# A change to a kernel

A Trainium2 kernel in raw Bass. Each change is traced through the code before it is run; then its result is given, and at the end why.

## The inputs

From the reference program:

~~~python
kernel_name = 'mk_adaln_ffn_d2_seqx_r8_b6a31a'
~~~

The reference program's inputs, by name, type and shape:

~~~text
x: float32 [8, 128, 128]
cond_1024: float32 [8, 128]
L0_cond_Wx: float32 [128, 128]
L0_cond_Wh: float32 [128, 128]
L0_cond_b: float32 [128]
L0_ffn_Wg: float32 [16, 128]
L0_ffn_W1: float32 [16, 128, 128]
L0_ffn_b1: float32 [16, 128]
L0_ffn_W2: float32 [16, 128, 128]
L0_ffn_b2: float32 [16, 128]
L0_ffn_W3: float32 [16, 128, 128]
L0_ffn_b3: float32 [16, 128]
L1_cond_weight: float32 [128, 128]
L1_ffn_W1: float32 [512, 128]
L1_ffn_b1: float32 [512]
L1_ffn_W2: float32 [128, 512]
L1_ffn_b2: float32 [128]
~~~

## The kernel

This version passes the check below. Parts that the changes do not touch are left out, as marked.

~~~python
from contextlib import ExitStack
import concourse.bass as bass
from concourse import mybir
ALU = mybir.AluOpType
ACT = mybir.ActivationFunctionType
AX_X = mybir.AxisListType.X
F32 = mybir.dt.float32
F32R = mybir.dt.float32r
BF16 = mybir.dt.bfloat16
P = 128
BATCH = 8
STEPS = 128
TOKENS = BATCH * STEPS
TILES = TOKENS // P
STEPS_PER_TILE = P // BATCH
BANK = 512
EXPERTS = 16
GROUPS = 4
TOP_GROUPS = 2
TOP_EXPERTS = 4
ROUTE_SCALE = 2.5
QB = 127.0
HIDDEN = 512
HB = HIDDEN // P
# ... lines 25 to 70 stand in the diff
        if kind == "W":
            return n // EXPERTS in ready_weights
# ... lines 73 to 84 stand in the diff
            if first + n - 1 == i:
# ... lines 86 to 124 stand in the diff
def bank_of(kind, i):
    if kind in ("SCORES", "WT", "Q"):
        return M
    if kind in ("X", "HP"):
        return R1 if i == TILES - 1 else R0
    return R1 if i == TILES - 1 else M
def bank_uses():
    count, place = [0, 0, 0], {}
    for kind, i in SCHEDULE:
        if kind in ("SCORES", "WT", "X", "Q", "HP", "T2", "OUT"):
            b = bank_of(kind, i)
# ... lines 136 to 139 left out
def adaln_ffn(nc, x_nat, xT, h0T, Wx, Wh, bh, WgT, W1T, W3T, W2T, b1T, b3T, b2e,
              condT, Wc, F1T, F2T, fb1, fb2, we_dram, out):
    with ExitStack() as ctx:
        def sb(name, shape, dt=F32):
            return ctx.enter_context(nc.sbuf_tensor(name, shape, dt))
        def psum(name):
            return ctx.enter_context(nc.psum_tensor(name, [P, BANK], F32))
        def sem(name):
            return ctx.enter_context(nc.semaphore(name))
        xT_sb = sb("xT_sb", [P, TOKENS])
        xn_sb = None
        h0_sb = sb("h0_sb", [P, BATCH])
        wx_sb, wh_sb = sb("wx_sb", [P, P]), sb("wh_sb", [P, P])
        bh_sb = sb("bh_sb", [1, P])
        ones_row = sb("ones_row", [1, BANK])
        hs = sb("hs", [P, TOKENS])
        hs_hi, hs_lo = sb("hs_hi", [P, TOKENS], F32R), sb("hs_lo", [P, TOKENS], F32R)
        w1_sb, w3_sb = sb("w1_sb", [P, EXPERTS * P]), sb("w3_sb", [P, EXPERTS * P])
        w2_sb = sb("w2_sb", [P, EXPERTS * P])
        w1_hi, w1_lo = sb("w1_hi", [P, EXPERTS * P], F32R), sb("w1_lo", [P, EXPERTS * P], F32R)
        w3_hi, w3_lo = sb("w3_hi", [P, EXPERTS * P], F32R), sb("w3_lo", [P, EXPERTS * P], F32R)
        b1_sb, b1_half, b3_sb = sb("b1_sb", [P, EXPERTS]), sb("b1_half", [P, EXPERTS]), sb("b3_sb", [P, EXPERTS])
        b2e_sb = sb("b2e_sb", [EXPERTS, P])
        wg_sb = sb("wg_sb", [P, EXPERTS])
        gate_t = sb("gate_t", [P, 4, 256])
        hid = sb("hid", [P, H_RING, 256])
        we_bc = sb("we_bc", [P, 2, EXPERTS, 256])
# ... lines 167 to 182 stand in the diff
        wc_sb, wc2 = sb("wc_sb", [P, P]), sb("wc2", [P, P])
        neg_half, d_sum, dT = sb("neg_half", [P, BATCH]), sb("d_sum", [P, BATCH]), sb("dT", [P, BATCH])
        dT_rep = sb("dT_rep", [P, P])
# ... lines 186 to 221 stand in the diff
        def wait_filled(eng, kind, i):
            b, n = USES[(kind, i)]
            eng.wait_ge(filled[b], n + 1)
        def wait_free(eng, kind, i):
            b, n = USES[(kind, i)]
            if n:
                eng.wait_ge(freed[b], n)
# ... lines 229 to 234 stand in the diff
            first, n = CHUNKS[c]
            return slice(first * P, (first + n) * P)
        def expert_cols(e):
            return slice(e * P, (e + 1) * P)
# ... lines 239 to 248 stand in the diff
            sp.dma_start(f2_sb[:], F2T).then_inc(l1_in, 16)
            sp.dma_start(w2_sb[:], W2T).then_inc(gate_in, 16)
            for kind, n in SCHEDULE:
                if kind == "WB":
                    first, k = CHUNKS[n]
                    cols = chunk_cols(n)
                    wait_read(sp, "WT", first + k - 1)
                    sp.dma_start(we_dram[:, cols], weT[:, cols]).then_inc(we_stored, 16)
                    sp.wait_ge(we_stored, 16 * (n + 1))
                    if n >= 2:
                        sp.wait_ge(hid_weighted, EXPERTS * (n - 1))
                    for q in range(4):
                        sp.dma_start(we_bc[:, n % 2, 4 * q:4 * q + 4, 0:k * P],
                                     we_dram[4 * q:4 * q + 4, cols].rearrange("(o e) t -> o e t", o=1)
                                     .broadcast_to([P, 4, k * P])).then_inc(we_loaded[n % 2], 16)
                if kind == "OUT":
                    wait_read(sp, "OUT", n)
                    sp.dma_start(out[n], out_sb[:, n, :]).then_inc(stored, 16)
            sp.wait_ge(stored, 16 * TILES)
        @block.gpsimd
        def _(pool):
            pool.memset(ones_row[:], 1.0).then_inc(ones_ready, 1)
            pool.memset(ident[:], 0.0).then_inc(ident_zero, 1)
            pool.wait_ge(ident_zero, 1)
            pool.affine_select(out=ident[:], in_=ident[:], compare_op=ALU.not_equal, fill=1.0,
                               base=0, pattern=[[-1, P]], channel_multiplier=1).then_inc(ident_ready, 1)
# ... lines 275 to 283 stand in the diff
                                       ALU.pow).then_inc(exp_ready, 1)
                if kind == "A":
                    w = chunk_of(n)[1] * P
                    pool.wait_ge(tanh_ready, n + 1)
                    pool.tensor_scalar(gate_t[:, n % 4, 0:w], gate_t[:, n % 4, 0:w], 1.0, 0.5,
                                       ALU.add, ALU.mult).then_inc(sig_ready, 1)
                if kind == "W":
                    c, e = divmod(n, EXPERTS)
                    w = chunk_of(n)[1] * P
                    pool.wait_ge(hid_ready, n + 1)
                    pool.wait_ge(we_loaded[c % 2], 64 * (c // 2 + 1))
                    pool.tensor_tensor(hid[:, n % H_RING, 0:w], hid[:, n % H_RING, 0:w],
                                       we_bc[:, c % 2, e, 0:w], ALU.mult).then_inc(hid_weighted, 1)
        @block.scalar
        def _(act):
            act.dma_start(bh_sb[:], bh).then_inc(xw_in, 16)
            act.dma_start(h0_sb[:], h0T).then_inc(rnn_in, 16)
            act.dma_start(b1_sb[:], b1T).then_inc(bias_in, 16)
            act.dma_start(b3_sb[:], b3T).then_inc(bias_in, 16)
            act.dma_start(wg_sb[:], WgT).then_inc(gate_in, 16)
            act.dma_start(b2e_sb[:], b2e).then_inc(gate_in, 16)
            act.dma_start(cond_sb[:], condT).then_inc(l1_in, 16)
            act.dma_start(wc_sb[:], Wc).then_inc(l1_in, 16)
            act.dma_start(fb1_bc[:], fb1.broadcast_to([P, HIDDEN])).then_inc(l1_in, 16)
            act.dma_start(fb2_bc[:], fb2.broadcast_to([P, P])).then_inc(l1_in, 16)
# ... lines 309 to 317 stand in the diff
                    if n == 0:
                        act.wait_ge(b1_halved, 1)
# ... lines 320 to 325 stand in the diff
        @block.vector
        def _(dve):
            links = [0]
            def link(ins):
                links[0] += 1
                ins.then_inc(chain, 1)
                dve.wait_ge(chain, links[0])
            dve.memset(zeros16[:], 0.0)
            dve.memset(gmax[:], -1.0)
# ... lines 335 to 390 stand in the diff
                if kind == "SPLIT":
                    cols = chunk_cols(n)
                    dve.wait_ge(h_ready, (CHUNKS[n][0] + CHUNKS[n][1]) * STEPS_PER_TILE)
# ... lines 394 to 413 stand in the diff
                if kind == "B":
                    e = n % EXPERTS
                    w = chunk_of(n)[1] * P
                    h = hid[:, n % H_RING, 0:w]
                    if n >= H_RING:
                        dve.wait_ge(y_done, n - H_RING + 1)
                    dve.wait_ge(sig_ready, n + 1)
                    dve.scalar_tensor_tensor(out=h, in0=a_ps[n % 2][:, 0:w], scalar=b1_sb[:, e:e + 1],
                                             in1=gate_t[:, n % 4, 0:w], op0=ALU.add, op1=ALU.mult).then_inc(p_done, 1)
                    dve.wait_ge(p_done, n + 1)
                    dve.wait_ge(b_ready, n + 1)
                    dve.scalar_tensor_tensor(out=h, in0=b_ps[n % 2][:, 0:w], scalar=b3_sb[:, e:e + 1],
                                             in1=h, op0=ALU.add, op1=ALU.mult).then_inc(hid_ready, 1)
                if kind == "FIN":
# ... lines 428 to 434 stand in the diff
                    dve.tensor_tensor(zT[:, cols].rearrange("p (t b) -> p t b", b=BATCH),
                                      x1T[:, cols].rearrange("p (t b) -> p t b", b=BATCH),
                                      ysT[:].rearrange("p (o b) -> p o b", o=1).broadcast_to([P, w // BATCH, BATCH]),
# ... lines 438 to 474 stand in the diff
                    dve.scalar_tensor_tensor(out=out_sb[:, n, :], in0=banks[b][:, 0:P], scalar=deq[:, 2 * n + 1:2 * n + 2],
                                             in1=x1b[:, n, :], op0=ALU.mult, op1=ALU.add).then_inc(freed[b], 1)
# ... lines 477 to 497 stand in the diff
                w = CHUNKS[c][1] * P
                if CHUNKS[c][1] == 1:
                    return pe.matmul(ps[:, 0:w], w32[:, ex], hs[:, cols], start=True, stop=True)
                pe.matmul(ps[:, 0:w], lo[:, ex], hs_hi[:, cols], start=True, stop=False)
                pe.matmul(ps[:, 0:w], hi[:, ex], hs_lo[:, cols], start=False, stop=False)
# ... lines 503 to 532 stand in the diff
                    c = n // EXPERTS
                    if n == 0:
# ... lines 535 to 541 stand in the diff
                    products(a_ps[n % 2], w1_sb, w1_hi, w1_lo, n).then_inc(a_ready, 1)
                if kind == "B":
                    if n >= 2:
                        pe.wait_ge(hid_ready, n - 1)
                    products(b_ps[n % 2], w3_sb, w3_hi, w3_lo, n).then_inc(b_ready, 1)
# ... lines 547 to 552 stand in the diff
                    pe.matmul(y_ps[:, 0:w], w2_sb[:, expert_cols(e)], hid[:, n % H_RING, 0:w],
                              start=(e == 0), stop=False).then_inc(y_done, 1)
                if kind == "FIN":
                    wait_read(pe, "WT", CHUNKS[n][0] + CHUNKS[n][1] - 1)
                    pe.matmul(y_ps[:, 0:CHUNKS[n][1] * P], b2e_sb[:], weT[:, chunk_cols(n)],
                              start=False, stop=True).then_inc(chunk_y, 1)
                if kind == "X":
                    bank = banks[bank_of(kind, n)]
                    c = next(k for k, (first, m) in enumerate(CHUNKS) if first <= n < first + m)
                    pe.wait_ge(x1_ready, c + 1)
                    wait_free(pe, kind, n)
                    pe.transpose(bank[:, 0:P], x1T[:, tile_cols(n)], ident[:])
                    pe.matmul(bank[:, P:2 * P], zT[:, tile_cols(n)], wc_sb[:], start=True, stop=True,
                              skip_group_check=True).then_inc(filled[bank_of(kind, n)], 1)
                if kind == "Q":
                    pe.wait_ge(q_ready, n + 1)
                    wait_free(pe, kind, n)
                    pe.transpose(m_ps[:, 0:P // 2].bitcast(BF16), q_bf[:, n % 2, :], ident_bf[:]).then_inc(filled[M], 1)
                if kind == "HP":
                    b = bank_of(kind, n)
                    wait_read(pe, "Q", n)
                    wait_free(pe, kind, n)
                    pe.matmul(banks[b][:], qT[:, n % 2, :], f1_q[:], start=True, stop=True).then_inc(filled[b], 1)
                if kind == "T2":
                    b = bank_of(kind, n)
                    pe.wait_ge(q2_ready, n + 1)
                    wait_free(pe, kind, n)
                    for k in range(HB):
                        last = pe.transpose(banks[b][:, k * P // 2:(k + 1) * P // 2].bitcast(BF16),
                                            q2_bf[:, n % 2, k * P:(k + 1) * P], ident_bf[:])
                    last.then_inc(filled[b], 1)
                if kind == "OUT":
                    b = bank_of(kind, n)
                    wait_read(pe, "T2", n)
                    wait_free(pe, kind, n)
                    for k in range(HB):
                        last = pe.matmul(banks[b][:, 0:P], q2T[:, n % 2, k * P:(k + 1) * P], f2_q[:, k, :],
# ... lines 590 to 631 left out
~~~

## The check

Each version is built for the chip and then run in the instruction-level simulator with its race detector on. The run must end, and the outputs must be finite and agree with the reference within bounds. A version can fail by a data race, a semaphore race, a deadlock, NaN or inf, wrong values, a read of memory that it has not written, or a refusal by the build. The simulator fills memory that was never written with NaN and refuses most reads of bytes that still belong to an earlier tile.

## Change 1, to the kernel above

~~~diff
--- before.py
+++ after.py
@@ -25,46 +25,55 @@
 MAGIC = 1.5 * 2.0 ** 23
 E_CONST = 2.718281828459045
 CHUNKS = [(0, 1), (1, 1), (2, 2), (4, 2), (6, 2)]
+LAST_CHUNK = len(CHUNKS) - 1
 JOBS = len(CHUNKS) * EXPERTS
 H_RING = 24
-W_LAG = 13
+W_LAG = 14
 Y_LAG = W_LAG + 2
 QUOTA = 0.43
-GATE_STEPS = 14
+GATE_STAGES = 21
+GATE_WAIT = 9
+GATE_TAIL_US = 5.0
+SETUP_STAGES = 10
+SETUP_STEP = 20
+GATE_PACE = 2
+L1_STAGES = ("X", "AMAX1", "SCALE1", "RECIP1", "ROUND1", "INT1", "Q", "HP", "GELU",
+             "AMAX2", "SCALE2", "RECIP2", "ROUND2", "INT2", "T2", "OUT")
 def chunk_of(j):
     return CHUNKS[j // EXPERTS]
-def build_schedule():
-    pieces = []
-    pos_l1 = {}
-    def at(k, kind, n):
-        pos_l1.setdefault(k, []).append((kind, n))
+def piece_cost(kind, n):
+    if kind in ("A", "B"):
+        return 0.213 if chunk_of(n)[1] == 1 else 0.321
+    if kind == "Y":
+        return 0.213 * chunk_of(n)[1]
+    return {"X": 0.32, "HP": 0.21, "T2": 0.2, "OUT": 0.2, "FIN": 0.2}.get(kind, 0.0)
+def expert_pieces():
+    pieces, later = [], []
     for k in range(JOBS + Y_LAG):
+        own = []
         if k < JOBS:
-            pieces += [("A", k), ("B", k)]
+            own += [("A", k), ("B", k)]
         if 0 <= k - W_LAG < JOBS:
-            pieces.append(("W", k - W_LAG))
+            own.append(("W", k - W_LAG))
         j = k - Y_LAG
         if j >= 0:
-            pieces.append(("Y", j))
-            if j % EXPERTS == EXPERTS - 1:
-                c = j // EXPERTS
-                pieces.append(("FIN", c))
-                for n in range(CHUNKS[c][1]):
-                    i = CHUNKS[c][0] + n
-                    for d, kind in enumerate(("X", "Q", "HP", "GELU", "Q2", "T2", "OUT")):
-                        at(k + 1 + d + 3 * n, kind, i)
-        for entry in pos_l1.pop(k, []):
-            pieces.append(entry)
-    for k in sorted(pos_l1):
-        pieces += pos_l1[k]
+            own.append(("Y", j))
+        for piece in own:
+            pieces.append(piece)
+            if later:
+                pieces.append(later.pop(0))
+        if j >= 0 and j % EXPERTS == EXPERTS - 1:
+            c = j // EXPERTS
+            pieces.append(("FIN", c))
+            first, n = CHUNKS[c]
+            for d in range(len(L1_STAGES) + n - 1):
+                for m in range(n):
+                    if 0 <= d - m < len(L1_STAGES):
+                        later.append((L1_STAGES[d - m], first + m))
+    return pieces + later
+def build_schedule():
+    pieces = expert_pieces()
     schedule, ready_chunks, ready_weights = [], set(), set()
-    credit, nxt = 0.0, 0
-    def cost(kind, n):
-        if kind in "AB":
-            return 0.213 if chunk_of(n)[1] == 1 else 0.321
-        if kind == "Y":
-            return 0.213 * chunk_of(n)[1]
-        return {"X": 0.32, "HP": 0.21, "T2": 0.2, "OUT": 0.2}.get(kind, 0.05)
     def open_now(kind, n, t):
         if kind == "A":
             return n // EXPERTS in ready_chunks
@@ -73,12 +82,6 @@
         if kind == "X":
             return t > STEPS // 2
         return True
-    def weights(i):
-        schedule.append(("WT", i))
-        for c, (first, n) in enumerate(CHUNKS):
-            if first + n - 1 == i:
-                schedule.append(("WB", c))
-                ready_weights.add(c)
     def tile_done(i):
         schedule.append(("SCORES", i))
         for c, (first, n) in enumerate(CHUNKS):
@@ -86,39 +89,43 @@
                 if n > 1:
                     schedule.append(("SPLIT", c))
                 ready_chunks.add(c)
+    def gate(stage):
+        schedule.append(("GATE", stage))
+        if (stage + 1) % GATE_STAGES == 0:
+            c = stage // GATE_STAGES
+            for i in range(CHUNKS[c][0], sum(CHUNKS[c])):
+                schedule.append(("WT", i))
+            schedule.append(("WB", c))
+            ready_weights.add(c)
+    credit, nxt, stage = 0.0, 0, 0
     for t in range(STEPS):
         schedule.append(("RNN", t))
         if t and t % STEPS_PER_TILE == 0:
             tile_done(t // STEPS_PER_TILE - 1)
-        since = t - GATE_STEPS + 6
-        if since > 0 and since % STEPS_PER_TILE == 0:
-            schedule.append(("GATE", since // STEPS_PER_TILE - 1))
-        since = t - GATE_STEPS
-        if since > 0 and since % STEPS_PER_TILE == 0:
-            weights(since // STEPS_PER_TILE - 1)
         credit = min(credit + QUOTA, 2 * QUOTA)
         while nxt < len(pieces) and credit > 0 and open_now(*pieces[nxt], t):
-            credit -= cost(*pieces[nxt])
+            credit -= piece_cost(*pieces[nxt])
             schedule.append(pieces[nxt])
             nxt += 1
+        if 0 <= t - SETUP_STEP < SETUP_STAGES:
+            schedule.append(("SETUP", t - SETUP_STEP))
+        for _ in range(GATE_PACE):
+            c = stage // GATE_STAGES
+            if c < LAST_CHUNK and t >= sum(CHUNKS[c]) * STEPS_PER_TILE + GATE_WAIT:
+                gate(stage)
+                stage += 1
     tile_done(TILES - 1)
-    done = [i for kind, i in schedule if kind == "WT"]
-    gates = [i for kind, i in schedule if kind == "GATE"]
     spent = 0.0
-    owed = [(2.0 if i < TILES - 1 else 4.5, "GATE", i) for i in range(TILES) if i not in gates]
-    owed += [(4.0 if i < TILES - 1 else 8.0, "WT", i) for i in range(TILES) if i not in done]
-    owed.sort()
-    while nxt < len(pieces) or owed:
-        if owed and (spent >= owed[0][0] or nxt == len(pieces) or not open_now(*pieces[nxt], STEPS)):
-            _, kind, i = owed.pop(0)
-            if kind == "WT":
-                weights(i)
-            else:
-                schedule.append((kind, i))
-            continue
+    while nxt < len(pieces):
         schedule.append(pieces[nxt])
-        spent += cost(*pieces[nxt])
+        spent += piece_cost(*pieces[nxt])
         nxt += 1
+        if spent > GATE_TAIL_US and stage < len(CHUNKS) * GATE_STAGES:
+            gate(stage)
+            stage += 1
+        while nxt < len(pieces) and not open_now(*pieces[nxt], STEPS):
+            gate(stage)
+            stage += 1
     return schedule
 SCHEDULE = build_schedule()
 M, R0, R1 = range(3)
@@ -167,16 +174,12 @@
         weT = sb("weT", [EXPERTS, TOKENS])
         e_const = sb("e_const", [P, EXPERTS])
         neg_scores, exp_neg = sb("neg_scores", [P, TILES, EXPERTS]), sb("exp_neg", [P, TILES, EXPERTS])
-        s_gate = sb("s_gate", [P, EXPERTS])
-        gmax = sb("gmax", [P, 8])
-        top8 = sb("top8", [P, 8])
-        above, equal, before = (sb(n, [P, EXPERTS]) for n in ("above", "equal", "before"))
-        n_above = sb("n_above", [P, 1])
-        fits = sb("fits", [P, EXPERTS])
-        g_sel, e_sel = sb("g_sel", [P, GROUPS]), sb("e_sel", [P, EXPERTS])
-        masked = sb("masked", [P, EXPERTS])
+        s_gate, masked, w_raw = (sb(n, [P, 2, EXPERTS]) for n in ("s_gate", "masked", "w_raw"))
+        gmax, top8 = sb("gmax", [P, 2, 8]), sb("top8", [P, 2, 8])
+        above, equal, before, fits = (sb(n, [P, 2, EXPERTS]) for n in ("above", "equal", "before", "fits"))
+        g_sel, e_sel = sb("g_sel", [P, 2, GROUPS]), sb("e_sel", [P, 2, EXPERTS])
+        n_above, w_sum, w_inv = (sb(n, [P, 2]) for n in ("n_above", "w_sum", "w_inv"))
         zeros16 = sb("zeros16", [P, EXPERTS])
-        w_raw, w_sum, w_inv = sb("w_raw", [P, EXPERTS]), sb("w_sum", [P, 1]), sb("w_inv", [P, 1])
         we = sb("we", [P, TILES, EXPERTS])
         x1T, zT = sb("x1T", [P, TOKENS]), sb("zT", [P, TOKENS])
         cond_sb, ysT, ys2 = sb("cond_sb", [P, BATCH]), sb("ysT", [P, BATCH]), sb("ys2", [P, BATCH])
@@ -186,36 +189,36 @@
         demod = sb("demod", [P, P])
         f1_sb, f2_sb = sb("f1_sb", [P, HIDDEN]), sb("f2_sb", [P, HIDDEN])
         f1_q, f2_q = sb("f1_q", [P, HIDDEN], BF16), sb("f2_q", [P, HB, P], BF16)
-        f_abs, f_scale, f_inv, f_scale_q = (sb(n, [P, 2]) for n in ("f_abs", "f_scale", "f_inv", "f_scale_q"))
+        f_abs, f_scale, f_inv = (sb(n, [P, 2]) for n in ("f_abs", "f_scale", "f_inv"))
         fb1_bc, fb2_bc = sb("fb1_bc", [P, HIDDEN]), sb("fb2_bc", [P, P])
         ident, ident_bf, ones_sq = sb("ident", [P, P]), sb("ident_bf", [P, P], BF16), sb("ones_sq", [P, P])
         x1b = sb("x1b", [P, TILES, P])
-        o_sb, q_f = sb("o_sb", [P, P]), sb("q_f", [P, P])
+        o_sb, q_f = sb("o_sb", [P, 2, P]), sb("q_f", [P, 2, P])
         q_bf, qT = sb("q_bf", [P, 2, P], BF16), sb("qT", [P, 2, P], BF16)
-        amax, xs, xinv = (sb(n, [P, 2 * TILES]) for n in ("amax", "xs", "xinv"))
-        x127, deq = sb("x127", [P, 2 * TILES]), sb("deq", [P, 2 * TILES])
+        amax, step, inv_step, deq = (sb(n, [P, 2 * TILES]) for n in ("amax", "step", "inv_step", "deq"))
         hp = sb("hp", [P, 4, HIDDEN])
-        q2_f, q2_bf, q2T = sb("q2_f", [P, HIDDEN]), sb("q2_bf", [P, 2, HIDDEN], BF16), sb("q2T", [P, 2, HIDDEN], BF16)
+        q2_f, q2_bf, q2T = sb("q2_f", [P, 2, HIDDEN]), sb("q2_bf", [P, 2, HIDDEN], BF16), sb("q2T", [P, 2, HIDDEN], BF16)
         out_sb = sb("out_sb", [P, TILES, P])
         rnn_ps = [psum("rnn0"), psum("rnn1")]
         a_ps, b_ps = [psum("a0"), psum("a1")], [psum("b0"), psum("b1")]
         y_ps, m_ps = psum("y_ps"), psum("m_ps")
         banks = [m_ps, rnn_ps[0], rnn_ps[1]]
-        rnn_in, xw_in, moe_in, gate_in, l1_in, bias_in = (sem(n) for n in (
-            "rnn_in", "xw_in", "moe_in", "gate_in", "l1_in", "bias_in"))
+        rnn_in, xw_in, x_in, moe_in, gate_in, l1_in, bias_in = (sem(n) for n in (
+            "rnn_in", "xw_in", "x_in", "moe_in", "gate_in", "l1_in", "bias_in"))
         ident_zero, ident_ready, ones_sq_ready, ones_ready, const_ready = (sem(n) for n in (
             "ident_zero", "ident_ready", "ones_sq_ready", "ones_ready", "const_ready"))
         z_ready, h_ready = sem("z_ready"), sem("h_ready")
-        w_split, hs_split = sem("w_split"), sem("hs_split")
+        w1_split, w3_hi_ready, w3_split, hs_split = (sem(n) for n in ("w1_split", "w3_hi_ready", "w3_split", "hs_split"))
         b1_halved = sem("b1_halved")
         a_ready, b_ready, tanh_ready, sig_ready = (sem(n) for n in ("a_ready", "b_ready", "tanh_ready", "sig_ready"))
         p_done, hid_ready, hid_weighted, y_done = (sem(n) for n in ("p_done", "hid_ready", "hid_weighted", "y_done"))
         chunk_y, x1_ready = sem("chunk_y"), sem("x1_ready")
-        exp_ready, we_ready = sem("exp_ready"), sem("we_ready")
+        exp_ready = sem("exp_ready")
+        gate_step = sem("gate_step")
         we_stored, we_loaded = sem("we_stored"), [sem("we_loaded0"), sem("we_loaded1")]
         filled = [sem(f"filled{n}") for n in range(3)]
         freed = [sem(f"freed{n}") for n in range(3)]
-        pre_pe, pre_dve, pre_pool = sem("pre_pe"), sem("pre_dve"), sem("pre_pool")
+        setup_pe, setup_dve, setup_pool = sem("setup_pe"), sem("setup_dve"), sem("setup_pool")
         q_ready, gelu_ready = sem("q_ready"), sem("gelu_ready")
         q2_ready, stored = sem("q2_ready"), sem("stored")
         chain = sem("chain")
@@ -229,6 +232,11 @@
         def wait_read(eng, kind, i):
             b, n = USES[(kind, i)]
             eng.wait_ge(freed[b], n + 1)
+        def rnn_bank(token, n):
+            if token < P:
+                return m_ps[:, token:token + n]
+            bank, at = divmod(token, BANK)
+            return rnn_ps[bank][:, at:at + n]
         def tile_cols(i):
             return slice(i * P, (i + 1) * P)
         def chunk_cols(c):
@@ -239,10 +247,10 @@
         block = ctx.enter_context(nc.Block())
         @block.sync
         def _(sp):
-            sp.dma_start(xT_sb[:, 0:BANK], xT[:, 0:BANK]).then_inc(xw_in, 16)
+            sp.dma_start(xT_sb[:, 0:P], xT[:, 0:P]).then_inc(xw_in, 16)
             sp.dma_start(wx_sb[:], Wx).then_inc(xw_in, 16)
             sp.dma_start(wh_sb[:], Wh).then_inc(rnn_in, 16)
-            sp.dma_start(xT_sb[:, BANK:TOKENS], xT[:, BANK:TOKENS]).then_inc(rnn_in, 16)
+            sp.dma_start(xT_sb[:, P:TOKENS], xT[:, P:TOKENS]).then_inc(x_in, 16)
             sp.dma_start(w1_sb[:], W1T).then_inc(moe_in, 16)
             sp.dma_start(w3_sb[:], W3T).then_inc(moe_in, 16)
             sp.dma_start(f1_sb[:], F1T).then_inc(l1_in, 16)
@@ -275,9 +283,14 @@
             pool.memset(e_const[:], E_CONST).then_inc(const_ready, 1)
             pool.memset(neg_half[:], -0.5).then_inc(const_ready, 1)
             pool.wait_ge(const_ready, 2)
-            pool.wait_ge(pre_dve, 2)
-            pool.tensor_tensor(dT[:], d_sum[:], neg_half[:], ALU.pow).then_inc(pre_pool, 1)
+            for q in range(EXPERTS * P // BANK):
+                cols = slice(q * BANK, (q + 1) * BANK)
+                pool.wait_ge(w3_hi_ready, q + 1)
+                pool.tensor_tensor(w3_lo[:, cols], w3_sb[:, cols], w3_hi[:, cols].bitcast(F32), ALU.subtract).then_inc(w3_split, 1)
             for kind, n in SCHEDULE:
+                if (kind, n) == ("SETUP", 3):
+                    pool.wait_ge(setup_dve, 4)
+                    pool.tensor_tensor(dT[:], d_sum[:], neg_half[:], ALU.pow).then_inc(setup_pool, 1)
                 if kind == "SCORES":
                     wait_read(pool, "SCORES", n)
                     pool.tensor_tensor(exp_neg[:, n, :], e_const[:], neg_scores[:, n, :],
@@ -309,9 +322,8 @@
             for kind, n in SCHEDULE:
                 if kind == "RNN":
                     cols = slice(n * BATCH, (n + 1) * BATCH)
-                    bank, at = divmod(n * BATCH, BANK)
                     act.wait_ge(z_ready, n + 1)
-                    act.activation(hs[:, cols], rnn_ps[bank][:, at:at + BATCH], ACT.Tanh).then_inc(h_ready, 1)
+                    act.activation(hs[:, cols], rnn_bank(n * BATCH, BATCH), ACT.Tanh).then_inc(h_ready, 1)
                 if kind == "A":
                     e = n % EXPERTS
                     w = chunk_of(n)[1] * P
@@ -320,6 +332,10 @@
                     act.wait_ge(a_ready, n + 1)
                     act.activation(gate_t[:, n % 4, 0:w], a_ps[n % 2][:, 0:w], ACT.Tanh,
                                    bias=b1_half[:, e:e + 1], scale=0.5).then_inc(tanh_ready, 1)
+                if kind == "T2":
+                    b = bank_of(kind, n)
+                    wait_filled(act, kind, n)
+                    act.activation(q2T[:, n % 2, :], banks[b][:, 0:HIDDEN // 2].bitcast(BF16), ACT.Copy).then_inc(freed[b], 1)
                 if kind == "GELU":
                     wait_read(act, "HP", n)
                     act.activation(hp[:, n % 4, :], hp[:, n % 4, :], ACT.Gelu).then_inc(gelu_ready, 1)
@@ -335,56 +351,109 @@
             dve.memset(ones_sq[:], 1.0).then_inc(ones_sq_ready, 1)
             dve.wait_ge(bias_in, 32)
             dve.tensor_scalar(b1_half[:], b1_sb[:], 0.5, None, ALU.mult).then_inc(b1_halved, 1)
-            dve.wait_ge(l1_in, 96)
-            link(dve.tensor_scalar(ysT[:], cond_sb[:], float(P) ** -0.5, None, ALU.mult))
-            dve.tensor_tensor(ys2[:], ysT[:], ysT[:], ALU.mult)
-            dve.tensor_tensor(wc2[:], wc_sb[:], wc_sb[:], ALU.mult)
-            dve.tensor_reduce(f_abs[:, 0:1], f1_sb[:], AX_X, ALU.add, apply_absolute_value=True)
-            link(dve.tensor_reduce(f_abs[:, 1:2], f2_sb[:], AX_X, ALU.add, apply_absolute_value=True))
-            dve.wait_ge(ident_ready, 1)
-            dve.tensor_copy(ident_bf[:], ident[:]).then_inc(pre_dve, 1)
-            dve.wait_ge(pre_dve, 1)
-            dve.wait_ge(pre_pe, 1)
-            dve.tensor_scalar(d_sum[:], m_ps[:, 0:BATCH], 1e-8, None, ALU.add).then_inc(pre_dve, 1)
-            link(dve.tensor_scalar(f_scale[:], m_ps[:, BATCH:BATCH + 2], 1.0 / (P * HIDDEN), 1e-5, ALU.mult, ALU.max))
-            dve.tensor_scalar(f_scale_q[:], f_scale[:], 1.0 / QB, None, ALU.mult)
-            link(dve.reciprocal(f_inv[:], f_scale[:]))
-            for k, (src, dst) in enumerate(((f1_sb[:], f1_q[:]), (f2_sb[:], f2_q[:].rearrange("p a b -> p (a b)")))):
-                link(dve.tensor_scalar(src, src, f_inv[:, k:k + 1], MAGIC, ALU.mult, ALU.add))
-                link(dve.tensor_scalar(src, src, MAGIC, -1.0, ALU.subtract, ALU.max))
-                link(dve.tensor_scalar(dst, src, 1.0, None, ALU.min))
-            dve.wait_ge(pre_pool, 1)
-            dve.tensor_copy(dT_rep[:].rearrange("p (t b) -> p t b", b=BATCH),
-                            dT[:].rearrange("p (o b) -> p o b", o=1).broadcast_to([P, STEPS_PER_TILE, BATCH])).then_inc(pre_dve, 1)
-            dve.wait_ge(pre_pe, 2)
-            dve.tensor_copy(demod[:], m_ps[:, 0:P]).then_inc(pre_dve, 1)
             dve.wait_ge(moe_in, 32)
-            for src, hi, lo in ((w1_sb, w1_hi, w1_lo), (w3_sb, w3_hi, w3_lo)):
-                for q in range(4):
-                    cols = slice(q * BANK, (q + 1) * BANK)
-                    link(dve.tensor_copy(hi[:, cols], src[:, cols]))
-                    dve.tensor_tensor(lo[:, cols], src[:, cols], hi[:, cols].bitcast(F32), ALU.subtract).then_inc(w_split, 1)
-            def select_top(values, n, k, sel):
-                link(dve.max(top8[:], values))
-                least = top8[:, k - 1:k]
-                v = values[:, 0:n]
-                dve.tensor_scalar(above[:, 0:n], v, least, None, ALU.is_gt)
-                link(dve.tensor_scalar(equal[:, 0:n], v, least, None, ALU.is_equal))
-                dve.tensor_reduce(n_above[:], above[:, 0:n], AX_X, ALU.add)
-                link(dve.tensor_tensor_scan(before[:, 0:n], equal[:, 0:n], zeros16[:, 0:n], 0.0, ALU.add, ALU.add))
-                link(dve.tensor_scalar(fits[:, 0:n], before[:, 0:n], n_above[:], float(k), ALU.add, ALU.is_le))
-                link(dve.tensor_tensor(fits[:, 0:n], fits[:, 0:n], equal[:, 0:n], ALU.mult))
-                link(dve.tensor_tensor(sel, fits[:, 0:n], above[:, 0:n], ALU.add))
-            def by_group(ap):
-                return ap.rearrange("p (g e) -> p g e", g=GROUPS)
-            def quantise_scale(slot):
-                a = slice(slot, slot + 1)
-                which = slice(slot % 2, slot % 2 + 1)
-                link(dve.tensor_scalar(xs[:, a], amax[:, a], 1e-5, None, ALU.max))
-                dve.tensor_scalar(deq[:, a], xs[:, a], f_scale_q[:, which], None, ALU.mult)
-                link(dve.reciprocal(xinv[:, a], xs[:, a]))
-                link(dve.tensor_scalar(x127[:, a], xinv[:, a], QB, None, ALU.mult))
+            for q in range(EXPERTS * P // BANK):
+                cols = slice(q * BANK, (q + 1) * BANK)
+                dve.tensor_copy(w3_hi[:, cols], w3_sb[:, cols]).then_inc(w3_hi_ready, 1)
+                link(dve.tensor_copy(w1_hi[:, cols], w1_sb[:, cols]))
+                dve.tensor_tensor(w1_lo[:, cols], w1_sb[:, cols], w1_hi[:, cols].bitcast(F32), ALU.subtract).then_inc(w1_split, 1)
+            def setup_stage(d):
+                if d == 0:
+                    dve.wait_ge(l1_in, 96)
+                    dve.wait_ge(ident_ready, 1)
+                    dve.tensor_copy(ident_bf[:], ident[:])
+                    dve.tensor_tensor(wc2[:], wc_sb[:], wc_sb[:], ALU.mult)
+                    return dve.tensor_scalar(ysT[:], cond_sb[:], float(P) ** -0.5, None, ALU.mult)
+                if d == 1:
+                    dve.tensor_reduce(f_abs[:, 0:1], f1_sb[:], AX_X, ALU.add, apply_absolute_value=True)
+                    return dve.tensor_tensor(ys2[:], ysT[:], ysT[:], ALU.mult)
+                if d == 2:
+                    return dve.tensor_reduce(f_abs[:, 1:2], f2_sb[:], AX_X, ALU.add, apply_absolute_value=True)
+                if d == 3:
+                    dve.wait_ge(setup_pe, 1)
+                    dve.tensor_scalar(d_sum[:], y_ps[:, 0:BATCH], 1e-8, None, ALU.add)
+                    return dve.tensor_scalar(f_scale[:], y_ps[:, BATCH:BATCH + 2], 1.0 / (P * HIDDEN), 1e-5, ALU.mult, ALU.max)
+                if d == 4:
+                    return dve.reciprocal(f_inv[:], f_scale[:])
+                f2_flat = f2_q[:].rearrange("p a b -> p (a b)")
+                if d == 5:
+                    dve.tensor_scalar(f1_sb[:], f1_sb[:], f_inv[:, 0:1], MAGIC, ALU.mult, ALU.add)
+                    return dve.tensor_scalar(f2_sb[:], f2_sb[:], f_inv[:, 1:2], MAGIC, ALU.mult, ALU.add)
+                if d == 6:
+                    dve.tensor_scalar(f1_sb[:], f1_sb[:], MAGIC, -1.0, ALU.subtract, ALU.max)
+                    return dve.tensor_scalar(f2_sb[:], f2_sb[:], MAGIC, -1.0, ALU.subtract, ALU.max)
+                if d == 7:
+                    dve.tensor_scalar(f1_q[:], f1_sb[:], 1.0, None, ALU.min)
+                    return dve.tensor_scalar(f2_flat, f2_sb[:], 1.0, None, ALU.min)
+                if d == 8:
+                    dve.wait_ge(setup_pool, 1)
+                    return dve.tensor_copy(dT_rep[:].rearrange("p (t b) -> p t b", b=BATCH),
+                                           dT[:].rearrange("p (o b) -> p o b", o=1).broadcast_to([P, STEPS_PER_TILE, BATCH]))
+                dve.wait_ge(setup_pe, 2)
+                return dve.tensor_copy(demod[:], y_ps[:, 0:P])
+            def select_stage(d, n, values, width, k, sel):
+                v = values[:, 0:n, 0:width]
+                least = top8[:, 0:n, k - 1:k].broadcast_to([P, n, width])
+                gt, eq, bf, ft = (m[:, 0:n, 0:width] for m in (above, equal, before, fits))
+                if d == 0:
+                    for i in range(n):
+                        ins = dve.max(top8[:, i, :], values[:, i, :])
+                elif d == 1:
+                    dve.tensor_tensor(gt, v, least, ALU.is_gt)
+                    ins = dve.tensor_tensor(eq, v, least, ALU.is_equal)
+                elif d == 2:
+                    ins = dve.tensor_reduce(n_above[:, 0:n], gt, AX_X, ALU.add)
+                elif d == 3:
+                    for i in range(n):
+                        ins = dve.tensor_tensor_scan(before[:, i, 0:width], equal[:, i, 0:width], zeros16[:, 0:width],
+                                                     n_above[:, i:i + 1], ALU.add, ALU.add)
+                elif d == 4:
+                    ins = dve.scalar_tensor_tensor(out=ft, in0=bf, scalar=float(k), in1=eq, op0=ALU.is_le, op1=ALU.mult)
+                else:
+                    ins = dve.tensor_tensor(sel, ft, gt, ALU.add)
+                return ins
+            def gate_stage(c, d):
+                first, n = CHUNKS[c]
+                s, m = s_gate[:, 0:n, :], masked[:, 0:n, :]
+                by_group = lambda ap: ap.rearrange("p n (g e) -> p (n g) e", g=GROUPS)
+                g = g_sel[:, 0:n, :].rearrange("p n (g o) -> p (n g) o", o=1).broadcast_to([P, n * GROUPS, EXPERTS // GROUPS])
+                if d == 0:
+                    dve.wait_ge(exp_ready, first + n)
+                    return dve.tensor_scalar(s, exp_neg[:, first:first + n, :], 1.0, None, ALU.add)
+                if d == 1:
+                    return dve.reciprocal(s, s)
+                if d == 2:
+                    return dve.tensor_reduce(gmax[:, 0:n, 0:GROUPS], s.rearrange("p n (g e) -> p n g e", g=GROUPS), AX_X, ALU.max)
+                if d < 9:
+                    return select_stage(d - 3, n, gmax, GROUPS, TOP_GROUPS, g_sel[:, 0:n, :])
+                if d == 9:
+                    return dve.tensor_tensor(by_group(m), by_group(s), g, ALU.mult)
+                if d == 10:
+                    return dve.scalar_tensor_tensor(out=by_group(m), in0=g, scalar=-1.0, in1=by_group(m),
+                                                    op0=ALU.add, op1=ALU.add)
+                if d < 17:
+                    return select_stage(d - 11, n, masked, EXPERTS, TOP_EXPERTS, e_sel[:, 0:n, :])
+                if d == 17:
+                    return dve.tensor_tensor(w_raw[:, 0:n, :], e_sel[:, 0:n, :], s, ALU.mult)
+                if d == 18:
+                    return dve.tensor_reduce(w_sum[:, 0:n], w_raw[:, 0:n, :], AX_X, ALU.add)
+                if d == 19:
+                    return dve.reciprocal(w_inv[:, 0:n], w_sum[:, 0:n])
+                return dve.scalar_tensor_tensor(out=we[:, first:first + n, :], in0=w_raw[:, 0:n, :], scalar=ROUTE_SCALE,
+                                                in1=w_inv[:, 0:n].rearrange("p (n o) -> p n o", o=1).broadcast_to([P, n, EXPERTS]),
+                                                op0=ALU.mult, op1=ALU.mult)
+            marks = {}
+            def mark(ins, key):
+                links[0] += 1
+                ins.then_inc(chain, 1)
+                marks[key] = links[0]
+            def after(key):
+                dve.wait_ge(chain, marks[key])
             for kind, n in SCHEDULE:
+                if kind == "SETUP":
+                    if n:
+                        dve.wait_ge(setup_dve, n)
+                    setup_stage(n).then_inc(setup_dve, 1)
                 if kind == "SCORES":
                     wait_filled(dve, kind, n)
                     dve.tensor_scalar(neg_scores[:, n, :], m_ps[:, 0:EXPERTS], -1.0, None, ALU.mult).then_inc(freed[M], 1)
@@ -394,20 +463,10 @@
                     link(dve.tensor_copy(hs_hi[:, cols], hs[:, cols]))
                     dve.tensor_tensor(hs_lo[:, cols], hs[:, cols], hs_hi[:, cols].bitcast(F32), ALU.subtract).then_inc(hs_split, 1)
                 if kind == "GATE":
-                    dve.wait_ge(exp_ready, n + 1)
-                    link(dve.tensor_scalar(s_gate[:], exp_neg[:, n, :], 1.0, None, ALU.add))
-                    link(dve.reciprocal(s_gate[:], s_gate[:]))
-                    link(dve.tensor_reduce(gmax[:, 0:GROUPS], by_group(s_gate[:]), AX_X, ALU.max))
-                    select_top(gmax[:], GROUPS, TOP_GROUPS, g_sel[:])
-                    g = g_sel[:].rearrange("p (g o) -> p g o", o=1).broadcast_to([P, GROUPS, EXPERTS // GROUPS])
-                    link(dve.tensor_tensor(by_group(masked[:]), by_group(s_gate[:]), g, ALU.mult))
-                    link(dve.scalar_tensor_tensor(out=by_group(masked[:]), in0=g, scalar=-1.0, in1=by_group(masked[:]),
-                                                  op0=ALU.add, op1=ALU.add))
-                    select_top(masked[:], EXPERTS, TOP_EXPERTS, e_sel[:])
-                    link(dve.tensor_tensor(w_raw[:], e_sel[:], s_gate[:], ALU.mult))
-                    link(dve.tensor_reduce(w_sum[:], w_raw[:], AX_X, ALU.add))
-                    link(dve.reciprocal(w_inv[:], w_sum[:]))
-                    dve.tensor_scalar(we[:, n, :], w_raw[:], w_inv[:], ROUTE_SCALE, ALU.mult, ALU.mult).then_inc(we_ready, 1)
+                    c, d = divmod(n, GATE_STAGES)
+                    if n:
+                        dve.wait_ge(gate_step, n)
+                    gate_stage(c, d).then_inc(gate_step, 1)
                 if kind == "WT":
                     wait_filled(dve, kind, n)
                     dve.tensor_copy(weT[:, tile_cols(n)], m_ps[0:EXPERTS, 0:P]).then_inc(freed[M], 1)
@@ -428,7 +487,7 @@
                     cols = chunk_cols(n)
                     w = CHUNKS[n][1] * P
                     if n == 0:
-                        dve.wait_ge(rnn_in, 48)
+                        dve.wait_ge(x_in, 16)
                         dve.wait_ge(xw_in, 48)
                     dve.wait_ge(chunk_y, n + 1)
                     link(dve.tensor_tensor(x1T[:, cols], y_ps[:, 0:w], xT_sb[:, cols], ALU.add))
@@ -438,37 +497,44 @@
                                       ALU.mult).then_inc(x1_ready, 1)
                 if kind == "X":
                     bank = banks[bank_of(kind, n)]
-                    if n == 0:
-                        dve.wait_ge(l1_in, 96)
                     wait_filled(dve, kind, n)
                     dve.tensor_tensor(x1b[:, n, :], bank[:, 0:P], fb2_bc[:], ALU.add)
-                    dve.tensor_tensor(o_sb[:], bank[:, P:2 * P], demod[:], ALU.mult).then_inc(freed[bank_of(kind, n)], 1)
-                    wait_read(dve, kind, n)
-                    link(dve.tensor_reduce(amax[:, 2 * n:2 * n + 1], o_sb[:], AX_X, ALU.max, apply_absolute_value=True))
-                    quantise_scale(2 * n)
-                    link(dve.tensor_scalar(q_f[:], o_sb[:], x127[:, 2 * n:2 * n + 1], MAGIC, ALU.mult, ALU.add))
-                    dve.tensor_scalar(q_bf[:, n % 2, :], q_f[:], MAGIC, None, ALU.subtract).then_inc(q_ready, 1)
+                    dve.tensor_tensor(o_sb[:, n % 2, :], bank[:, P:2 * P], demod[:], ALU.mult).then_inc(freed[bank_of(kind, n)], 1)
+                which = 0 if kind.endswith("1") else 1
+                one = slice(2 * n + which, 2 * n + which + 1)
+                if kind == "AMAX1":
+                    wait_read(dve, "X", n)
+                    mark(dve.tensor_reduce(amax[:, one], o_sb[:, n % 2, :], AX_X, ALU.max, apply_absolute_value=True), (kind, n))
+                if kind == "AMAX2":
+                    dve.wait_ge(gelu_ready, n + 1)
+                    mark(dve.tensor_reduce(amax[:, one], hp[:, n % 4, :], AX_X, ALU.max, apply_absolute_value=True), (kind, n))
+                if kind in ("SCALE1", "SCALE2"):
+                    after((f"AMAX{which + 1}", n))
+                    mark(dve.tensor_scalar(step[:, one], amax[:, one], 1e-5, 1.0 / QB, ALU.max, ALU.mult), (kind, n))
+                if kind in ("RECIP1", "RECIP2"):
+                    after((f"SCALE{which + 1}", n))
+                    dve.tensor_scalar(deq[:, one], step[:, one], f_scale[:, which:which + 1], None, ALU.mult)
+                    mark(dve.reciprocal(inv_step[:, one], step[:, one]), (kind, n))
+                if kind == "ROUND1":
+                    after(("RECIP1", n))
+                    mark(dve.tensor_scalar(q_f[:, n % 2, :], o_sb[:, n % 2, :], inv_step[:, one], MAGIC, ALU.mult, ALU.add), (kind, n))
+                if kind == "ROUND2":
+                    after(("RECIP2", n))
+                    mark(dve.tensor_scalar(q2_f[:, n % 2, :], hp[:, n % 4, :], inv_step[:, one], MAGIC, ALU.mult, ALU.add), (kind, n))
+                if kind == "INT1":
+                    after(("ROUND1", n))
+                    dve.tensor_scalar(q_bf[:, n % 2, :], q_f[:, n % 2, :], MAGIC, QB, ALU.subtract, ALU.min).then_inc(q_ready, 1)
+                if kind == "INT2":
+                    after(("ROUND2", n))
+                    dve.tensor_scalar(q2_bf[:, n % 2, :], q2_f[:, n % 2, :], MAGIC, QB, ALU.subtract, ALU.min).then_inc(q2_ready, 1)
                 if kind == "Q":
                     wait_filled(dve, kind, n)
-                    dve.tensor_scalar(qT[:, n % 2, :], m_ps[:, 0:P // 2].bitcast(BF16), -QB - 1.0, QB,
-                                      ALU.max, ALU.min).then_inc(freed[M], 1)
+                    dve.tensor_copy(qT[:, n % 2, :], m_ps[:, 0:P // 2].bitcast(BF16)).then_inc(freed[M], 1)
                 if kind == "HP":
                     wait_filled(dve, kind, n)
                     b = bank_of(kind, n)
                     dve.scalar_tensor_tensor(out=hp[:, n % 4, :], in0=banks[b][:], scalar=deq[:, 2 * n:2 * n + 1],
                                              in1=fb1_bc[:], op0=ALU.mult, op1=ALU.add).then_inc(freed[b], 1)
-                if kind == "Q2":
-                    s = 2 * n + 1
-                    dve.wait_ge(gelu_ready, n + 1)
-                    link(dve.tensor_reduce(amax[:, s:s + 1], hp[:, n % 4, :], AX_X, ALU.max, apply_absolute_value=True))
-                    quantise_scale(s)
-                    link(dve.tensor_scalar(q2_f[:], hp[:, n % 4, :], x127[:, s:s + 1], MAGIC, ALU.mult, ALU.add))
-                    dve.tensor_scalar(q2_bf[:, n % 2, :], q2_f[:], MAGIC, None, ALU.subtract).then_inc(q2_ready, 1)
-                if kind == "T2":
-                    b = bank_of(kind, n)
-                    wait_filled(dve, kind, n)
-                    dve.tensor_scalar(q2T[:, n % 2, :], banks[b][:, 0:HIDDEN // 2].bitcast(BF16), -QB - 1.0, QB,
-                                      ALU.max, ALU.min).then_inc(freed[b], 1)
                 if kind == "OUT":
                     b = bank_of(kind, n)
                     wait_filled(dve, kind, n)
@@ -477,21 +543,13 @@
         @block.tensor
         def _(pe):
             pe.wait_ge(xw_in, 48)
-            pe.matmul(rnn_ps[0][:], wx_sb[:], xT_sb[:, 0:BANK], start=True, stop=False, skip_group_check=True)
             pe.wait_ge(ones_ready, 1)
-            pe.matmul(rnn_ps[0][:], bh_sb[:], ones_row[:], start=False, stop=False, skip_group_check=True)
-            def second_bank():
-                pe.matmul(rnn_ps[1][:], wx_sb[:], xT_sb[:, BANK:TOKENS], start=True, stop=False, skip_group_check=True)
-                pe.matmul(rnn_ps[1][:], bh_sb[:], ones_row[:], start=False, stop=False, skip_group_check=True)
-            def demodulation():
-                pe.wait_ge(ones_sq_ready, 1)
-                pe.wait_ge(pre_dve, 1)
-                pe.matmul(m_ps[:, 0:BATCH], wc2[:], ys2[:], start=True, stop=True, skip_group_check=True)
-                pe.matmul(m_ps[:, BATCH:BATCH + 2], ones_sq[:], f_abs[:], start=True, stop=True,
-                          skip_group_check=True).then_inc(pre_pe, 1)
-            def demod_rows():
-                pe.wait_ge(pre_dve, 3)
-                pe.transpose(m_ps[:, 0:P], dT_rep[:], ident[:]).then_inc(pre_pe, 1)
+            def rnn_inputs(i):
+                ps = rnn_bank(i * P, P)
+                pe.matmul(ps, wx_sb[:], xT_sb[:, tile_cols(i)], start=(i in (0, 1, BANK // P)), stop=False,
+                          skip_group_check=True)
+                pe.matmul(ps, bh_sb[:], ones_row[:, 0:P], start=False, stop=False, skip_group_check=True)
+            rnn_inputs(0)
             def products(ps, w32, hi, lo, j):
                 c, e = divmod(j, EXPERTS)
                 cols, ex = chunk_cols(c), expert_cols(e)
@@ -503,30 +561,36 @@
                 return pe.matmul(ps[:, 0:w], hi[:, ex], hs_hi[:, cols], start=False, stop=True)
             for kind, n in SCHEDULE:
                 if kind == "RNN":
-                    bank, at = divmod(n * BATCH, BANK)
                     if n == 0:
-                        pe.wait_ge(rnn_in, 48)
+                        pe.wait_ge(rnn_in, 32)
                     else:
                         pe.wait_ge(h_ready, n)
                     prev = h0_sb[:] if n == 0 else hs[:, (n - 1) * BATCH:n * BATCH]
-                    pe.matmul(rnn_ps[bank][:, at:at + BATCH], wh_sb[:], prev, start=False, stop=True,
+                    pe.matmul(rnn_bank(n * BATCH, BATCH), wh_sb[:], prev, start=False, stop=True,
                               skip_group_check=True).then_inc(z_ready, 1)
-                    if n == 0:
-                        second_bank()
-                    if n == 8:
-                        demodulation()
-                    if n == 14:
-                        demod_rows()
+                    if n == 2:
+                        pe.wait_ge(x_in, 16)
+                    if 2 <= n < 2 + TILES - 1:
+                        rnn_inputs(n - 1)
+                if (kind, n) == ("SETUP", 2):
+                    pe.wait_ge(ones_sq_ready, 1)
+                    pe.wait_ge(setup_dve, 3)
+                    pe.matmul(y_ps[:, 0:BATCH], wc2[:], ys2[:], start=True, stop=True, skip_group_check=True)
+                    pe.matmul(y_ps[:, BATCH:BATCH + 2], ones_sq[:], f_abs[:], start=True, stop=True,
+                              skip_group_check=True).then_inc(setup_pe, 1)
+                if (kind, n) == ("SETUP", 8):
+                    pe.wait_ge(setup_dve, 9)
+                    pe.transpose(y_ps[:, 0:P], dT_rep[:], ident[:]).then_inc(setup_pe, 1)
                 if kind == "SCORES":
                     if n == 0:
                         pe.wait_ge(gate_in, 48)
-                        pe.wait_ge(pre_dve, 4)
                     if n == TILES - 1:
                         pe.wait_ge(h_ready, STEPS)
                     wait_free(pe, kind, n)
                     pe.matmul(m_ps[:, 0:EXPERTS], hs[:, tile_cols(n)], wg_sb[:], start=True, stop=True).then_inc(filled[M], 1)
                 if kind == "WT":
-                    pe.wait_ge(we_ready, n + 1)
+                    c = next(k for k, (first, m) in enumerate(CHUNKS) if first <= n < first + m)
+                    pe.wait_ge(gate_step, (c + 1) * GATE_STAGES)
                     wait_free(pe, kind, n)
                     pe.transpose(m_ps[0:EXPERTS, 0:P], we[:, n, :], ident[:]).then_inc(filled[M], 1)
                 if kind == "A":
@@ -535,7 +599,8 @@
                         pe.wait_ge(moe_in, 32)
                     if CHUNKS[c][1] > 1:
                         first_big = min(k for k, ch in enumerate(CHUNKS) if ch[1] > 1)
-                        pe.wait_ge(w_split, 8)
+                        pe.wait_ge(w1_split, EXPERTS * P // BANK)
+                        pe.wait_ge(w3_split, EXPERTS * P // BANK)
                         pe.wait_ge(hs_split, c - first_big + 1)
                     if n >= 2:
                         pe.wait_ge(p_done, n - 1)
@@ -547,6 +612,8 @@
                 if kind == "Y":
                     c, e = divmod(n, EXPERTS)
                     w = chunk_of(n)[1] * P
+                    if n == 0:
+                        pe.wait_ge(setup_dve, SETUP_STAGES)
                     if e == 0 and c:
                         pe.wait_ge(x1_ready, c)
                     pe.wait_ge(hid_weighted, n + 1)
~~~

### Trace

1. Hunks in order.
- Constants: `W_LAG` 14, `Y_LAG` 16, 21 gate stages, 10 setup stages from t=20, 16 `L1_STAGES`.
- `expert_pieces`/`build_schedule`: layer-1 stages interleaved through `later`; `GATE` per stage per chunk; `SETUP` at t=20..29.
- Buffers: gate buffers get a dim of 2; `o_sb`, `q_f`, `q2_f` double; `step`, `inv_step`.
- Semaphores: `x_in`, `w1_split`, `w3_hi_ready`, `w3_split`, `gate_step`, `setup_*`.
- `rnn_bank`: tile 0 goes to `m_ps`.
- SP: xT split at 128, the rest on `x_in`.
- Pool: `w3_lo` subtraction; `dT` at SETUP 3.
- ACT: RNN reads `rnn_bank`; takes the `T2` copy into `q2T`.
- DVE: splits, `setup_stage` on `y_ps`, staged gate, `mark`/`after` quantisation.
- PE: `rnn_inputs` per tile, setup matmuls into `y_ps`, new waits for WT, A, Y.

2. Do the new RNN input matmuls collide with ACT? Steps 0..15 use `m_ps` (tokens 0..127). `rnn_inputs(n-1)` runs at n=2..8 and writes tiles 1..3 into `rnn0` columns 128..511, tiles 4..7 into `rnn1`. ACT first reads `rnn0` at step 16, behind `z_ready` 17, which a later matmul raises; the Trainium skill, "PSUM — Partial Sum Buffer", states that matmuls complete in program order. No shared bank is touched at the same time.

3. Written bits. `start=(i in (0, 1, 4))` clears each bank once; tiles 2, 3, 5, 6, 7 find clear bits and overwrite, and the bias and `wh_sb` matmuls add. DMA counts: `xw_in` 3×16=48, `rnn_in` Wh+h0=32, `x_in` 16, waited at n=2. The constants agree.

4. SCORES 0 overwrites `m_ps[:, 0:16]`. It is scheduled after RNN 16, whose `pe.wait_ge(h_ready, 16)` covers every ACT read of `m_ps`. The removed `pre_dve` 4 wait guarded setup use of `m_ps`, which now sits in `y_ps`.

5. Setup on `y_ps`. PE at SETUP 2 waits `setup_dve` 3 (`wc2`, `ys2`, `f_abs`). Stage 3 waits `setup_pe` 1. Pool waits `setup_dve` 4. Stage 8 waits `setup_pool`. The transpose waits 9, stage 9 waits `setup_pe` 2, and Y 0 waits `setup_dve` 10. Where is Y 0 in PE order? Chunk 0 opens at t=16; its gate starts at t=16+9=25, two stages per step, so stage 20 falls at t=35. W 0 needs `ready_weights`, and Y 0 follows it, later than SETUP 9 at t=29. No cycle arises. `ident_bf`, `f1_q`, `f2_q`, `demod` reach PE and DVE through that same wait of 10 followed by `chunk_y` and `filled`.

6. Weight splits. Pool waits `w3_hi_ready` q+1, which follows `moe_in` 32 on DVE. PE waits 4 on both split semaphores, and 4 increments exist on each. `w3_lo` is F32R written by Pool; whether Pool may write F32R, the Trainium skill does not say. It stays a build risk.

7. Gate values. The scan now starts from `n_above`, and `is_le k` times `eq` reproduces `fits`. Each stage waits `gate_step` n, so all earlier stages have completed. `gmax` is memset to -1 over both rows. The 4-D reduce in stage 2 and the AP initial value of the scan are new forms; their legality is not settled by the printed lines. WT waits (c+1)·21, and WT is scheduled right after that stage.

8. Can the schedule block in the loop? Chunk 3 opens its gate at t=96+9=105 and ends at t=115. Chunk 4 runs in the tail, and the inner `while` forces stages when W 64 is closed. That loop stops once `ready_weights` holds 4, so `stage` never passes 105.

9. Quantisation values. `step = max(amax,1e-5)/127`, `deq = step·f_scale`, and |x·inv_step| ≤ 127 up to rounding, so dropping the lower clamp changes nothing. `which` is 0 for `...1` and 1 for `...2`, giving slots 2n and 2n+1, as HP and OUT read them. `deq` carries no increment, but the `reciprocal` after it does, and ROUND waits on it. Since one counter gates in-order DVE work, this matches how `link` covers unmarked writes.

10. Slot reuse distance. Tile stages pop one per own piece: 4 per k up to k=79, 2 per k to k=93, then 1. Chunk 3's FIN is at k=79; its 32 stages take k=80..93 (28), 94 and 95 (2), leaving 2: these are d=15 (OUT 6 then T2 7) and d=16 (OUT 7 equivalent). Corrected with tile numbers: chunk 3 holds tiles 4, 5; the order ends T2 4 (d=14), INT2 5, OUT 4, T2 5, OUT 5. The leftover two are T2 5 and OUT 5, emitted after FIN 4, ahead of chunk 4's stages. Tile n+2 therefore always starts after OUT n in program order.

11. The moved write of `q2T[:, n % 2]` on ACT: is PE's OUT n-2 read finished? ACT waits `filled` for T2 n, raised by a transpose after the OUT n-2 matmuls, so PE's order closes it. OUT n waits `wait_read(pe, "T2", n)`. `q2_bf` slot n%2: INT2 n on DVE follows DVE's OUT n-2 wait on `filled`, which follows T2 n-2 on PE. `o_sb`, `q_f`, `q2_f` reuse is covered by `after` waits on later marks.

12. `freed[b]` now has two incrementers, DVE and ACT. Can they cross? Each use's PE write waits `wait_free`, `freed[b] >= n`, then raises `filled` n+1, and only that use's reader increments. The increments are serialised, so each wait value has one source. T2 n bank reads by ACT are likewise apart from DVE reads of M, as the next fill waits for the free. ACT order: T2 precedes RNN or A entries in the same schedule order as PE, so no backwards wait appears.

13. First uses of the RNN banks. R0 by X 0: `t > 64`, after RNN 65's wait on `h_ready` 65, past the last `rnn0` read at step 63. R1 serves tile 7 only, after SCORES 7 waits `h_ready` 128. `later` pops stages in order, so HP cannot precede X.

14. Removed waits in X: `l1_in` 96 is now in setup stage 0, earlier on DVE. `gate_t[n%4]` written by ACT relies on `a_ready`, with A n waiting `p_done` n-1. `H_RING` 24 exceeds `Y_LAG` 16. WB n waits `hid_weighted` 16(n-1): WB 2 at t≈83 needs W 15; if W 15 came later in the schedule only SP blocks, and W 15 needs only WB 0, so it still resolves. Pending OUT stores gate nothing.

15. Weighing. No race, deadlock or value fault follows from the printed lines. The remaining exposure is a build refusal of a new form: the Pool F32R write, the 4-D reduce, or the ACT bf16 copy from PSUM. The riskiest new access is SCORES 0 overwriting `m_ps` just read by ACT, closed by `pe.wait_ge(h_ready, n)` at n=16. The version is expected to pass.

Verdict before the run: it passes the check (chance of passing: 66 in 100).

### Result

The version passed the check.

## Why change 1 passed

A near version failed with a data race:

~~~text
PsumBankConflict: PSUM bank conflict (core 0): Activation READ(rnn0) and the earlier PE WRITE(rnn0) both use PSUM bank 0, partitions 0-31, and nothing orders them: the earlier instruction is PE instruction #6 and engine Activation is only synchronized with PE instructions through #5.
Prior Instruction I-2088 :  PE Matmult wait:S[x_in]>=16 out=[dt.float32@rnn0_set+128:[[512, 128], [1, 128]]] in=[dt.float32@xT_sb_set+128:[[1024, 128], [1, 128]], dt.float32@wx_sb_set:[[128, 128], [1, 128]]] start_tensor_calc=False stop_tensor_calc=False tile_size=(128, 128) tile_position=(0, 0) 
[cut]
~~~

From that version to this one:

~~~diff
--- before.py
+++ after.py
@@ -233,4 +233,9 @@
             b, n = USES[(kind, i)]
             eng.wait_ge(freed[b], n + 1)
+        def rnn_bank(token, n):
+            if token < P:
+                return m_ps[:, token:token + n]
+            bank, at = divmod(token, BANK)
+            return rnn_ps[bank][:, at:at + n]
         def tile_cols(i):
             return slice(i * P, (i + 1) * P)
@@ -318,7 +323,6 @@
                 if kind == "RNN":
                     cols = slice(n * BATCH, (n + 1) * BATCH)
-                    bank, at = divmod(n * BATCH, BANK)
                     act.wait_ge(z_ready, n + 1)
-                    act.activation(hs[:, cols], rnn_ps[bank][:, at:at + BATCH], ACT.Tanh).then_inc(h_ready, 1)
+                    act.activation(hs[:, cols], rnn_bank(n * BATCH, BATCH), ACT.Tanh).then_inc(h_ready, 1)
                 if kind == "A":
                     e = n % EXPERTS
@@ -542,7 +546,7 @@
             pe.wait_ge(ones_ready, 1)
             def rnn_inputs(i):
-                at = i * P % BANK
-                ps = rnn_ps[i * P // BANK][:, at:at + P]
-                pe.matmul(ps, wx_sb[:], xT_sb[:, tile_cols(i)], start=(at == 0), stop=False, skip_group_check=True)
+                ps = rnn_bank(i * P, P)
+                pe.matmul(ps, wx_sb[:], xT_sb[:, tile_cols(i)], start=(i in (0, 1, BANK // P)), stop=False,
+                          skip_group_check=True)
                 pe.matmul(ps, bh_sb[:], ones_row[:, 0:P], start=False, stop=False, skip_group_check=True)
             rnn_inputs(0)
@@ -558,5 +562,4 @@
             for kind, n in SCHEDULE:
                 if kind == "RNN":
-                    bank, at = divmod(n * BATCH, BANK)
                     if n == 0:
                         pe.wait_ge(rnn_in, 32)
@@ -564,5 +567,5 @@
                         pe.wait_ge(h_ready, n)
                     prev = h0_sb[:] if n == 0 else hs[:, (n - 1) * BATCH:n * BATCH]
-                    pe.matmul(rnn_ps[bank][:, at:at + BATCH], wh_sb[:], prev, start=False, stop=True,
+                    pe.matmul(rnn_bank(n * BATCH, BATCH), wh_sb[:], prev, start=False, stop=True,
                               skip_group_check=True).then_inc(z_ready, 1)
                     if n == 2:
~~~

The weak place is `rnn_inputs(n - 1)`. It writes input products into PSUM at steps 2 to 8, while ACT is still reading the recurrence.

In the near version `ps = rnn_ps[i * P // BANK][:, at:at + P]` put tiles 0 and 1 both in `rnn0`. PE issued two input matmuls and RNN 0, 1 and 2 (#1 to #5). It then issued #6, I-2088: `wait:S[x_in]>=16`, `rnn0_set+128`, `start_tensor_calc=False`, the tile 1 matmul. ACT's read for step 2 waits `z_ready` 3, which covers only #5, as the message says.

The columns are disjoint, but the rule is per bank and quadrant. It comes from the message and from the Trainium skill, "PSUM — Partial Sum Buffer", which states that disjoint columns still collide on trn2.

`if token < P: return m_ps[:, token:token + n]` prevents this. Steps 0 to 15 use `m_ps`. ACT first reads `rnn0` at step 16 behind `z_ready` 17, raised by a matmul that follows all input matmuls; the same page states that matmuls complete in program order. `start=(i in (0, 1, BANK // P))` clears the written bits of each of the three banks at its first write. SCORES 0 reuses `m_ps` after `pe.wait_ge(h_ready, n)` at n=16.

The kernel before change 1 filled `rnn0` whole before RNN 0. A chip run: not run.

The trace in hindsight. The forecast was right. Step 2 decided it, closing the conflict that the near version shows; step 15 ranked SCORES 0 as riskiest instead.

Step 10 has two false counts, neither harmful. "4 per k up to k=79": it is 2 for k<14, 3 for k=14 and 15, 4 for k=16 to 79. "OUT 6 then T2 7": the leftover stages are T2 5 and OUT 5, as the step corrects itself.

Steps 11 and 12 rested on left-out lines: the end of `bank_uses` and the increment on PE's OUT matmul. The result settles that the build accepts the Pool F32R write, the 4-D reduce, the scan seeded from `n_above` and the ACT bf16 copy from PSUM.

To carry over. When a PSUM fill is split and its pieces are moved into a loop where another engine reads PSUM, list for each piece the bank it writes and the bank being read at that step. Disjoint columns of one bank and quadrant still conflict unless something orders the two: the reader after that matmul, as by a semaphore that this matmul or a later one raises, or the matmul after the read.
